# A change to a kernel

A Trainium2 kernel in Tile for eight cores. Each change is traced through the code before it is run; then its result is given, and at the end why.

## The inputs

From the reference program:

~~~python
kernel_name = 'mk_xattn_ffn_d1_seqx_r4_336b1c'
~~~

The reference program's inputs, by name, type and shape, before any split over the cores:

~~~text
x: bfloat16 [8, 256, 256]
ctx_1024: bfloat16 [8, 256, 256]
L0_xattn_W_q: bfloat16 [256, 256]
L0_xattn_W_k: bfloat16 [256, 256]
L0_xattn_W_v: bfloat16 [256, 256]
L0_xattn_b_v: bfloat16 [256]
L0_xattn_W_o: bfloat16 [256, 256]
L0_xattn_b_o: bfloat16 [256]
L0_ffn_wg: bfloat16 [256, 8]
L0_ffn_w1: bfloat16 [8, 256, 1024]
L0_ffn_b1: bfloat16 [8, 1024]
L0_ffn_w2: bfloat16 [8, 1024, 256]
L0_ffn_b2: bfloat16 [8, 256]
~~~

## The kernel

This version passes the check below.

~~~python
import contextlib
import numpy as np
import ml_dtypes
import concourse.bass as bass
from concourse import mybir
from concourse.libnrt import PhysicalAddress, get_dma_mask_from_physical, logical_to_physical_core_id
BF = mybir.dt.bfloat16
F32 = mybir.dt.float32
I32 = mybir.dt.int32
U32 = mybir.dt.uint32
ET = mybir.EngineType
ALU = mybir.AluOpType
ACT = mybir.ActivationFunctionType
AX = mybir.AxisListType
R8 = ("core_a", "core_b", "hbm")
NEG = -1.0e30
C_ID, C_ON, C_KR, A_END = 0, 128, 256, 258
C_N0, C_N1, C_T0, C_T1, M_END = 0, 128, 256, 384, 512
C_US, C_IO, C_E8, C_END = 0, 128, 640, 648
def input_shard_spec():
    return {"x": (R8, None, None), "ctx_1024": (R8, None, None)}
def _tables():
    p = np.arange(128)[:, None]
    f = np.arange(128)[None, :]
    a = np.zeros((128, A_END), np.float32)
    a[:, C_ID:C_ID + 128] = p == f
    a[:, C_KR] = -(p[:, 0] % 32 == 16).astype(np.float32)
    a[:, C_ON:C_ON + 128] = 1.0
    m = np.zeros((128, M_END), np.float32)
    c = np.zeros((128, C_END), np.float32)
    strict = np.where(f < p, 0.0, NEG)
    first = strict.copy()
    first[0, 0] = 0.0
    m[:, C_N0:C_N0 + 128] = first
    m[:, C_N1:C_N1 + 128] = strict
    m[:, C_T0:C_T0 + 128] = first.T
    m[:, C_T1:C_T1 + 128] = strict.T
    c[:, C_US:C_US + 128] = p < f
    c[:, C_IO:C_IO + 512] = np.arange(512)[None, :] - 256.0
    c[:, C_E8:C_E8 + 8] = np.arange(8)[None, :]
    rank = np.zeros((8, 128, 8), np.float32)
    for r in range(8):
        rank[r, :, :r] = 1.0
    bf = ml_dtypes.bfloat16
    return a.astype(bf), m.astype(bf), c.astype(bf), rank
def kernel(tc, ins, outs):
    nc = tc.nc
    out = outs[0]
    V, S, G, T = nc.vector, nc.scalar, nc.gpsimd, nc.tensor
    atab, mtab, ctab, rtab = _tables()
    atab = nc.inline_tensor(atab, "atab")
    mtab = nc.inline_tensor(mtab, "mtab")
    ctab = nc.inline_tensor(ctab, "ctab")
    rtab = nc.inline_tensor(rtab, "rtab")
    with contextlib.ExitStack() as es:
        cp = es.enter_context(tc.tile_pool(name="consts", bufs=1))
        wp = es.enter_context(tc.tile_pool(name="weights", bufs=1))
        ap = es.enter_context(tc.tile_pool(name="acts", bufs=1))
        tp = es.enter_context(tc.tile_pool(name="tmp", bufs=2))
        ps = es.enter_context(tc.tile_pool(name="ps", bufs=1, space=bass.MemoryType.PSUM))
        def big(name, shape=(128, 512), dt=F32):
            return ps.tile(list(shape), dt, tag="w", bufs=4, name=name)
        def ex(name, shape=(128, 512), dt=F32):
            return ps.tile(list(shape), dt, tag="e", bufs=2, name=name)
        def one(name, shape=(128, 512), dt=F32):
            return ps.tile(list(shape), dt, tag="q", bufs=2, name=name)
        S.preload_act_table_set("natural_log_exp_and_others")
        x_sb = ap.tile([128, 2, 256], BF, name="x_sb")
        c_sb = ap.tile([128, 2, 256], BF, name="c_sb")
        cta = cp.tile([128, A_END], BF, name="cta")
        mt = cp.tile([128, M_END], BF, name="mt")
        ct = cp.tile([128, C_END], BF, name="ct")
        wraw = {n: wp.tile([128, 2, 256], BF, name="w" + n) for n in "qkvo"}
        ld = lambda n: ins["L0_xattn_W_" + n][:, :].rearrange("(k p) f -> p k f", p=128)
        rt = cp.tile([128, 8], F32, name="rt")
        bob = cp.tile([128, 256], BF, name="bob")
        bvb = cp.tile([128, 256], BF, name="bvb")
        wg = wp.tile([128, 2, 8], BF, name="wg")
        b1p = cp.tile([128, 128], BF, name="b1p")
        boT = cp.tile([128, 2], BF, name="boT")
        b2sb = cp.tile([128, 256], BF, name="b2sb")
        G.memset(b2sb[:], 0.0)
        nc.sync.dma_start(out=x_sb[:], in_=ins["x"][0].rearrange("(a p) d -> p a d", p=128))
        nc.scalar.dma_start(out=c_sb[:], in_=ins["ctx_1024"][0].rearrange("(a p) d -> p a d", p=128))
        nc.sync.dma_start(out=cta[:], in_=atab[:, :])
        nc.sync.dma_start(out=wraw["q"][:], in_=ld("q"))
        nc.sync.dma_start(out=wraw["k"][:], in_=ld("k"))
        nc.sync.dma_start(out=mt[:], in_=mtab[:, :])
        nc.sync.dma_start(out=wg[:], in_=ins["L0_ffn_wg"][:, :].rearrange("(k p) e -> p k e", p=128))
        nc.sync.dma_start(out=wraw["v"][:], in_=ld("v"))
        nc.sync.dma_start(out=wraw["o"][:], in_=ld("o"))
        nc.sync.dma_start(out=bvb[:], in_=ins["L0_xattn_b_v"][:].unsqueeze(0).to_broadcast([128, 256]))
        nc.sync.dma_start(out=bob[:], in_=ins["L0_xattn_b_o"][:].unsqueeze(0).to_broadcast([128, 256]))
        nc.sync.dma_start(out=boT[:], in_=ins["L0_xattn_b_o"][:].rearrange("(k p) -> p k", p=128))
        nc.sync.dma_start(out=ct[:], in_=ctab[:, :])
        nc.sync.dma_start(out=b2sb[0:8, :], in_=ins["L0_ffn_b2"][:, :])
        nc.sync.dma_start(out=b1p[0:64, :], in_=ins["L0_ffn_b1"][:, :].rearrange("e (t p) -> (e t) p", p=128))
        w1, w2 = [], []
        for e in range(8):
            a = wp.tile([128, 2, 1024], BF, name=f"w1_{e}")
            b = wp.tile([128, 8, 256], BF, name=f"w2_{e}")
            w1.append(a)
            w2.append(b)
        def load_expert(e):
            nc.sync.dma_start(out=w1[e][:], in_=ins["L0_ffn_w1"][e].rearrange("(k p) h -> p k h", p=128))
            nc.sync.dma_start(out=w2[e][:], in_=ins["L0_ffn_w2"][e].rearrange("(k p) h -> p k h", p=128))
        for e in range(7):
            load_expert(e)
        ident = cta[:, C_ID:C_ID + 128]
        ones = cta[:, C_ON:C_ON + 128]
        ustrict = ct[:, C_US:C_US + 128]
        zz = cp.tile([128, 512], BF, name="zz")
        wqp = wp.tile([128, 2, 16, 32], BF, name="wqp")
        wkp = wp.tile([128, 2, 16, 32], BF, name="wkp")
        krow = cp.tile([128, 1], F32, name="krow")
        eps = cp.tile([128, 1], F32, name="eps")
        mpad = ap.tile([128, 2, 16, 32], BF, name="mpad")
        va = ap.tile([128, 2, 16, 17], BF, name="va")
        xn = ap.tile([128, 2, 256], BF, name="xn")
        cT = ap.tile([128, 2, 256], BF, name="cT")
        xT = ap.tile([128, 2, 256], BF, name="xT")
        kb = ap.tile([128, 4, 256], BF, name="kb")
        qb = ap.tile([128, 4, 256], BF, name="qb")
        qb2 = ap.tile([128, 4, 256], BF, name="qb2")
        pT = ap.tile([128, 3, 16, 128], BF, name="pT")
        mtmp = ap.tile([128, 2, 2, 2, 4], F32, name="mtmp")
        crow = cp.tile([1, 16], F32, name="crow")
        vtmp = ap.tile([128, 2, 256], F32, name="vtmp")
        xrT = ap.tile([128, 2, 256], BF, name="xrT")
        woT = wp.tile([128, 2, 256], BF, name="woT")
        wgo = wp.tile([128, 2, 2, 8], BF, name="wgo")
        wgc = wp.tile([128, 2, 8], F32, name="wgc")
        wgh = wp.tile([128, 2, 2, 8], BF, name="wgh")
        acc = ap.tile([128, 2, 256], F32, name="acc")
        x2 = ap.tile([128, 2, 256], BF, name="x2")
        at = ap.tile([128, 2, 256], BF, name="at")
        aT = ap.tile([128, 2, 256], BF, name="aT")
        rden = ap.tile([128, 2, 16], F32, name="rden")
        mx = ap.tile([128, 2, 8], F32, name="mx")
        b1T = cp.tile([128, 64], F32, name="b1T")
        idx = ap.tile([128, 2, 8], U32, name="idx")
        rs2 = ap.tile([128, 2], F32, name="rs2")
        nmr = ap.tile([128, 2], F32, name="nmr")
        nm = ap.tile([128, 2], F32, name="nm")
        V.memset(zz[:], 0.0)
        V.memset(wqp[:], 0.0)
        V.memset(eps[:], 1e-5)
        G.memset(wkp[:], 0.0)
        G.memset(mpad[:], 0.0)
        G.memset(va[:, :, :, 16:17], 1.0)
        G.memset(b1p[64:128, :], 0.0)
        G.memset(crow[:, 0:8], 1.0)
        G.memset(crow[:, 8:16], 0.0)
        pid = G.partition_id()
        G.dma_start(out=rt[:], in_=rtab[bass.ds(pid, 1), :, :].rearrange("o p r -> (o p) r"))
        vcopy = lambda o, i: V.tensor_copy(out=o, in_=i)
        scopy = lambda o, i: S.copy(out=o, in_=i)
        def mask4(c):
            return mt[:, c:c + 128].unsqueeze(1).to_broadcast([128, 4, 128])
        def transp_t(w, src, t):
            for k in range(2):
                T.transpose(w[:, k, :], src[:, t, k * 128:(k + 1) * 128], ident)
        sched = tc.manual_schedule(engines={ET.PE, ET.DVE, ET.Activation, ET.Pool})
        sched.__enter__()
        warm = big("warm")
        creg = {}
        for eng, et in ((T, ET.PE), (S, ET.Activation), (V, ET.DVE)):
            for v in (1, 2, 256):
                r = nc.alloc_register(et, f"c{v}_{et.name}")
                eng.reg_mov(r, v)
                creg[et, v] = r
        def dummy(n, cols=512):
            for i in range(n):
                T.matmul(warm[:, 0:cols], lhsT=zz[:, 0:128], rhs=zz[:, 0:cols], start=True, stop=True)
        dummy(5)
        mv1 = tp.tile([128, 2, 2], F32, name="mv1")
        st1 = [tp.tile([128, 6], F32, name=f"st1{t}", tag="st") for t in range(2)]
        for t in range(2):
            V.bn_stats(out=st1[t][:], in_=x_sb[:, t, :])
        for t in range(2):
            V.bn_aggr(out=mv1[:, t, :], in_=st1[t][:])
        rs1 = tp.tile([128, 2], F32, name="rs1")
        S.activation(out=rs1[:], in_=mv1[:, :, 1], func=ACT.Ln, bias=eps[:])
        S.activation(out=rs1[:], in_=rs1[:], func=ACT.Exp, scale=-0.5)
        cps_ = [ex(f"tpc{t}", (128, 2, 128), BF) for t in range(2)]
        for t in range(2):
            transp_t(cps_[t], c_sb, t)
        def xr_setup():
            xrp = big("xrp", (128, 2, 256), BF)
            for t in range(2):
                for k in range(2):
                    T.transpose(xrp[:, k, t * 128:(t + 1) * 128], x_sb[:, t, k * 128:(k + 1) * 128], ident)
            return xrp
        xrp = xr_setup()
        vcopy(cT[:, :, 0:128], cps_[0][:])
        scopy(cT[:, :, 128:256], cps_[1][:])
        S.activation(out=wqp[:, :, :, 0:16], in_=wraw["q"][:].rearrange("p k (h c) -> p k h c", c=16), func=ACT.Copy, scale=0.25)
        V.tensor_copy(out=krow[:], in_=cta[:, C_KR:C_KR + 1])
        V.tensor_copy(out=wkp[:, :, :, 0:16], in_=wraw["k"][:].rearrange("p k (h c) -> p k h c", c=16))
        for t in range(2):
            V.tensor_scalar(out=xn[:, t, :], in0=x_sb[:, t, :], scalar1=mv1[:, t, 0:1], scalar2=rs1[:, t:t + 1], op0=ALU.subtract, op1=ALU.mult)
        kps = [big(f"kps{i}") for i in range(2)]
        for q in range(1):
            for k in range(2):
                T.matmul(kps[q // 2][:, (q % 2) * 256:(q % 2 + 1) * 256], lhsT=wkp[:, k, 4 * q:4 * q + 4, :].rearrange("p h c -> p (h c)"), rhs=cT[:, k, :], start=(k == 0), stop=(k == 1))
        xps_ = [ex(f"tpx{t}", (128, 2, 128), BF) for t in range(2)]
        for t in range(2):
            transp_t(xps_[t], xn, t)
            (scopy if t else vcopy)(xT[:, :, t * 128:(t + 1) * 128], xps_[t][:])
        qps = [one(f"qps{i}", (128, 2, 256)) for i in range(2)]
        for q in range(1, 4):
            for k in range(2):
                T.matmul(kps[q // 2][:, (q % 2) * 256:(q % 2 + 1) * 256], lhsT=wkp[:, k, 4 * q:4 * q + 4, :].rearrange("p h c -> p (h c)"), rhs=cT[:, k, :], start=(k == 0), stop=(k == 1))
        for q in range(4):
            for k in range(2):
                T.matmul(qps[q // 2][:, q % 2, :], lhsT=wqp[:, k, 4 * q:4 * q + 4, :].rearrange("p h c -> p (h c)"), rhs=xT[:, k, :], start=(k == 0 and q % 2 == 0), stop=(k == 1), skip_group_check=True)
        S.activation(out=kb[:, 0:2, :].rearrange("p q t -> p (q t)"), in_=kps[0][:], func=ACT.Identity, bias=krow[:])
        V.tensor_scalar(out=kb[:, 2:4, :].rearrange("p q t -> p (q t)"), in0=kps[1][:], scalar1=krow[:], scalar2=None, op0=ALU.add)
        scopy(xrT[:], xrp[:])
        V.tensor_copy(out=qb[:, 0:2, :], in_=qps[0][:])
        S.copy(out=qb[:, 2:4, :], in_=qps[1][:])
        def vproj():
            vps = ex("vps", (128, 2, 256))
            for t in range(2):
                for k in range(2):
                    T.matmul(vps[:, t], lhsT=cT[:, k, t * 128:(t + 1) * 128], rhs=wraw["v"][:, k, :], start=(k == 0), stop=(k == 1))
            scopy(vtmp[:], vps[:])
            G.tensor_tensor(out=va[:, :, :, 0:16], in0=vtmp[:].rearrange("p t (h c) -> p t h c", c=16), in1=bvb[:].rearrange("p (h c) -> p h c", c=16).unsqueeze(1).to_broadcast([128, 2, 16, 16]), op=ALU.add)
        def pair(tiles, lhs, rhs, jp, mask):
            for q in range(4):
                for j2 in range(2):
                    P = slice(64 * jp + 32 * j2, 64 * jp + 32 * j2 + 32)
                    T.matmul(tiles[j2][:, q * 128:(q + 1) * 128], lhsT=lhs(P, q), rhs=rhs(P, q), start=(q == 0 or mask is None), stop=(mask is None), skip_group_check=True)
            if mask is not None:
                for j2 in range(2):
                    T.matmul(tiles[j2][:], lhsT=ident, rhs=mask4(mask), start=False, stop=True, skip_group_check=True)
            return [w[:].rearrange("p (q i) -> p q i", q=4) for w in tiles]
        def sunit(nm, t, jt, jp, mask):
            return pair([big(f"{nm}{jp}{j2}") for j2 in range(2)], lambda P, q: qb[P, q, t * 128:(t + 1) * 128], lambda P, q: kb[P, q, jt * 128:(jt + 1) * 128], jp, mask)
        def tunit(blk, kt, t, jp, mask, al):
            us = pair([al(f"t{blk}{jp}{j2}") for j2 in range(2)], lambda P, q: kb[P, q, kt * 128:(kt + 1) * 128], lambda P, q: qb2[P, q, t * 128:(t + 1) * 128], jp, mask)
            for j2 in range(2):
                S.activation(out=pT[:, blk].rearrange("p (q j) i -> p j q i", j=4)[:, 2 * jp + j2], in_=us[j2], func=ACT.Exp)
        mx4 = mpad[:].rearrange("p t (q j) c -> p t j q c", j=4)
        def addmax(t, jp, eng):
            P = slice(64 * jp, 64 * jp + 64)
            for q in range(4):
                T.matmul(qps[q // 2][P, q % 2, t * 128:(t + 1) * 128], lhsT=mpad[:, t, 4 * q + 2 * jp:4 * q + 2 * jp + 2, :].rearrange("p h c -> p (h c)"), rhs=ident, start=False, stop=True, skip_group_check=True)
            for i in range(2):
                eng(qb2[P, 2 * i:2 * i + 2, t * 128:(t + 1) * 128], qps[i][P, :, t * 128:(t + 1) * 128])
        def rmax(dst, u):
            V.tensor_reduce(out=dst, in_=u, axis=AX.X, op=ALU.max)
        def s0(jp):
            return sunit("s0_", 0, 0, jp, C_N0)
        def s1(jt, jp):
            return sunit(f"s1{jt}_", 1, jt, jp, C_N1 if jt else None)
        def max0(jp, us):
            for j2 in range(2):
                rmax(mx4[:, 0, 2 * jp + j2, :, 16], us[j2])
        def max1(jt, jp, us):
            for j2 in range(2):
                rmax(mtmp[:, jp, jt, j2], us[j2])
        def both1(jp):
            V.tensor_tensor(out=mx4[:, 1, 2 * jp:2 * jp + 2, :, 16], in0=mtmp[:, jp, 0], in1=mtmp[:, jp, 1], op=ALU.max)
        def t0(jp, al):
            tunit(0, 0, 0, jp, C_T0, al)
        def t1(jp, al):
            tunit(1, 0, 1, jp, None, al)
        def t2(jp, al):
            tunit(2, 1, 1, jp, C_T1, al)
        def small_setup():
            wsum = big("wsum", (128, 8))
            for k in range(2):
                T.matmul(wsum[:], lhsT=ones, rhs=wg[:, k, :], start=(k == 0), stop=(k == 1))
            V.scalar_tensor_tensor(out=wgc[:], in0=wsum[:].unsqueeze(1).to_broadcast([128, 2, 8]), scalar=-1.0 / 256, in1=wg[:], op0=ALU.mult, op1=ALU.add)
            V.tensor_copy(out=wgh[:, 0], in_=wgc[:])
            V.tensor_tensor(out=wgh[:, 1], in0=wgc[:], in1=wgh[:, 0], op=ALU.subtract)
        def wo_setup():
            wop = ex("wop", (128, 2, 256), BF)
            for t in range(2):
                for k in range(2):
                    T.transpose(wop[:, k, t * 128:(t + 1) * 128], wraw["o"][:, t, k * 128:(k + 1) * 128], ident)
            scopy(woT[:], wop[:])
        gTe = ap.tile([128, 2, 128], BF, name="gTe")
        every = [ap.tile([128, 8, 256], BF, name=f"every{t}") for t in range(2)]
        vproj()
        wo_setup()
        small_setup()
        u = s0(0)
        max0(0, u)
        G.memset(gTe[:], 0.0)
        for t in range(2):
            G.memset(every[t][:], 0.0)
        u = s0(1)
        max0(1, u)
        u = s1(0, 0)
        max1(0, 0, u)
        addmax(0, 0, scopy)
        u = s1(1, 0)
        max1(1, 0, u)
        both1(0)
        addmax(0, 1, scopy)
        u = s1(0, 1)
        max1(0, 1, u)
        t0(0, ex)
        addmax(1, 0, scopy)
        u = s1(1, 1)
        max1(1, 1, u)
        both1(1)
        t1(0, big)
        t0(1, ex)
        addmax(1, 1, vcopy)
        t2(0, big)
        avp = {0: one("avp0")}
        lps = [avp[0][:, 304:312]]
        wgb = big("wgp")
        wgp = wgb[:, 0:16].rearrange("p (k e) -> p k e", k=2)
        for k in range(2):
            for i in range(4):
                kd, hl = i % 2, i // 2
                T.matmul(wgp[:, k], lhsT=woT[:, kd, k * 128:(k + 1) * 128], rhs=wgh[:, hl, kd, :], start=(i == 0 and k == 0), stop=(i == 3), skip_group_check=True)
        T.matmul(wgb[:, 16:80], lhsT=b1p[:], rhs=ident[:, 0:64], start=False, stop=True, skip_group_check=True)
        V.tensor_copy(out=wgo[:, 0], in_=wgp)
        V.tensor_tensor(out=wgo[:, 1], in0=wgp, in1=wgo[:, 0], op=ALU.subtract)
        V.tensor_copy(out=b1T[:], in_=wgb[:, 16:80])
        t1(1, ex)
        t2(1, big)
        avp[1] = one("avp1")
        lps.append(avp[1][:, 304:312])
        def lps0(t):
            for i in range(4):
                kd, hl = i % 2, i // 2
                T.matmul(lps[t], lhsT=xrT[:, kd, t * 128:(t + 1) * 128], rhs=wgh[:, hl, kd, :], start=(i == 0), stop=False, skip_group_check=True)
                T.matmul(lps[t], lhsT=boT[:, kd:kd + 1].to_broadcast([128, 128]), rhs=wgh[:, hl, kd, :], start=False, stop=False, skip_group_check=True)
        for i in range(2):
            T.matmul(avp[0][:], lhsT=zz[:, 0:128], rhs=zz[:], start=True, stop=True, skip_group_check=True)
        lps0(0)
        lps0(1)
        def dummy3(n):
            for i in range(n):
                T.matmul(dm[:], lhsT=zz[:, 0:128], rhs=zz[:], start=True, stop=True, skip_group_check=True)
        def av(t, js):
            a = avp[t]
            for j in js:
                for q in range(4):
                    h = 4 * q + j
                    o = a[:, h * 17:h * 17 + 17]
                    if t == 0:
                        T.matmul(o, lhsT=pT[:, 0, h, :], rhs=va[:, 0, h, :], start=False, stop=True, skip_group_check=True)
                    else:
                        T.matmul(o, lhsT=pT[:, 1, h, :], rhs=va[:, 0, h, :], start=False, stop=False, skip_group_check=True)
                        T.matmul(o, lhsT=pT[:, 2, h, :], rhs=va[:, 1, h, :], start=False, stop=True, skip_group_check=True)
        def norm(t):
            av4 = avp[t][:, 0:272].rearrange("p (h c) -> p h c", c=17)
            V.reciprocal(out=rden[:, t, :], in_=av4[:, :, 16])
            V.tensor_tensor(out=at[:, t].rearrange("p (h c) -> p h c", c=16), in0=av4[:, :, 0:16], in1=rden[:, t, :].unsqueeze(2).to_broadcast([128, 16, 16]), op=ALU.mult)
        def attT(t, eng):
            w = ex(f"tpa{t}", (128, 2, 128), BF)
            transp_t(w, at, t)
            eng(aT[:, :, t * 128:(t + 1) * 128], w[:])
        ow = {}
        def oproj0(t):
            w = ow[t] = big(f"ow{t}", (128, 2, 256))
            T.matmul(w[:, 0], lhsT=ident, rhs=x_sb[:, t], start=True, stop=False)
            T.matmul(w[:, 0], lhsT=ident, rhs=bob[:], start=False, stop=False)
        def oproj(t):
            for k in range(2):
                T.matmul(ow[t][:, 0], lhsT=aT[:, k, t * 128:(t + 1) * 128], rhs=wraw["o"][:, k, :], start=False, stop=(k == 1))
        def logits(t):
            for i in range(4):
                k, hl = i % 2, i // 2
                T.matmul(lps[t], lhsT=aT[:, k, t * 128:(t + 1) * 128], rhs=wgo[:, hl, k, :], start=False, stop=(i == 3), skip_group_check=True)
            V.max(out=mx[:, t, :], in_=lps[t])
            V.max_index(out=idx[:, t, :], in_max=mx[:, t, :], in_values=lps[t])
        mv2 = tp.tile([128, 2, 2], F32, name="mv2")
        def stats(t):
            st = tp.tile([128, 6], F32, name=f"st2{t}", tag="st")
            V.bn_stats(out=st[:], in_=ow[t][:, 0])
            V.bn_aggr(out=mv2[:, t, :], in_=st[:])
            if t == 0:
                G.tensor_scalar(out=nm[:, t:t + 1], in0=mv2[:, t, 0:1], scalar1=-1.0, scalar2=None, op0=ALU.mult)
            S.activation(out=rs2[:, t:t + 1], in_=mv2[:, t, 1:2], func=ACT.Ln, bias=eps[:])
            S.activation(out=rs2[:, t:t + 1], in_=rs2[:, t:t + 1], func=ACT.Exp, scale=-0.5)
        def norm2(t):
            S.activation(out=nmr[:, t:t + 1], in_=nm[:, t:t + 1], func=ACT.Copy, scale=rs2[:, t:t + 1])
            S.activation(out=x2[:, t], in_=ow[t][:, 0], func=ACT.Identity, scale=rs2[:, t:t + 1], bias=nmr[:, t:t + 1])
        call = ap.tile([128, 8, 16], F32, name="call")
        cstack = contextlib.ExitStack()
        cc = cstack.enter_context(tc.collective(replica_groups=[list(range(8))], shared_outs=[call[:]], sems=1))
        av(0, range(4))
        norm(0)
        av(1, (0, 1))
        dm = ex("dm")
        av(1, (2, 3))
        norm(1)
        dummy3(2)
        attT(0, scopy)
        oproj0(0)
        attT(1, scopy)
        logits(0)
        oproj(0)
        oproj0(1)
        stats(0)
        logits(1)
        oproj(1)
        def bank(name, tag, bufs, shape=(128, 2, 256), dt=F32):
            return ps.tile(list(shape), dt, tag={"h": "w", "d": "e", "y": "q"}[tag], bufs=bufs, name=name)
        e8 = ct[:, C_E8:C_E8 + 8].unsqueeze(1).unsqueeze(1).to_broadcast([128, 2, 2, 8])
        msk = ap.tile([128, 2, 2, 8], BF, name="msk")
        m12 = ap.tile([128, 2, 8], BF, name="m12")
        cum = ap.tile([128, 2, 2, 8], BF, name="cum")
        i4 = idx[:, :, 0:2].rearrange("p t k -> p k t").unsqueeze(3).to_broadcast([128, 2, 2, 8])
        stats(1)
        norm2(0)
        V.tensor_tensor(out=msk[:], in0=e8, in1=i4, op=ALU.is_equal)
        V.tensor_tensor(out=cum[:], in0=e8, in1=i4, op=ALU.is_gt)
        V.tensor_tensor(out=m12[:], in0=msk[:, 0], in1=msk[:, 1], op=ALU.add)
        yy = [bank(f"y{i}", "y", 2) for i in range(2)]
        for y in yy:
            T.matmul(y[:].rearrange("p a b -> p (a b)"), lhsT=zz[:, 0:128], rhs=zz[:], start=True, stop=True)
        ra = ex("ra")
        cb = ex("cb")
        lq = ra[:, 16:48].rearrange("p (k t e) -> p k t e", k=2, t=2)
        for k in range(2):
            for t in range(2):
                T.matmul(cb[:, 0:8], lhsT=ones, rhs=msk[:, k, t, :], start=(k == 0 and t == 0), stop=(k == 1 and t == 1), skip_group_check=True)
        for t in range(2):
            T.matmul(cb[:, 16:32], lhsT=ones, rhs=msk[:, :, t, :], start=(t == 0), stop=(t == 1), skip_group_check=True)
        for k in range(2):
            for t in range(2):
                T.matmul(cb[:, 8:16], lhsT=ones, rhs=cum[:, k, t, :], start=(k == 0 and t == 0), stop=(k == 1 and t == 1), skip_group_check=True)
        for k in range(2):
            T.matmul(ra[:, 8:16], lhsT=ones, rhs=msk[:, k, 0, :], start=(k == 0), stop=False, skip_group_check=True)
        for t in range(2):
            for k in range(2):
                T.matmul(ra[:, t * 8:t * 8 + 8], lhsT=ustrict, rhs=msk[:, k, t, :], start=False, stop=(k == 1), skip_group_check=True)
        T.matmul(ra[:, 16:48], lhsT=ustrict, rhs=msk[:].rearrange("p k t e -> p (k t e)"), start=True, stop=False, skip_group_check=True)
        T.matmul(lq[:, :, 1, :], lhsT=ones, rhs=msk[:, :, 0, :], start=False, stop=True, skip_group_check=True)
        for i in range(3):
            T.matmul(yy[1][:].rearrange("p a b -> p (a b)"), lhsT=zz[:, 0:128], rhs=zz[:], start=True, stop=True)
        lsel = ap.tile([128, 2, 8], F32, name="lsel")
        pe_ = [[ap.tile([128, 256], BF, name=f"pe{t}_{e}") for e in range(8)] for t in range(2)]
        def onehot(e):
            for t in range(2):
                o, i = pe_[t][e][:], ct[:, C_IO:C_IO + 256]
                if e >= 2:
                    o, i = (z.shape_from_register(V.shape_register(e)) for z in (o, i))
                V.tensor_scalar(out=o, in0=i, scalar1=lsel[:, t, e:e + 1], scalar2=None, op0=ALU.is_equal)
        ni = ap.tile([1, 16], I32, name="ni")
        V.tensor_tensor(out=ni[:], in0=cb[0:1, 0:16], in1=crow[:], op=ALU.max)
        V.scalar_tensor_tensor(out=lsel[:], in0=m12[:], scalar=-256.0, in1=ra[:, 0:16].rearrange("p (t e) -> p t e", t=2), op0=ALU.mult, op1=ALU.add)
        V.tensor_scalar(out=x2[:, 1], in0=ow[1][:, 0], scalar1=mv2[:, 1, 0:1], scalar2=rs2[:, 1:2], op0=ALU.subtract, op1=ALU.mult)
        onehot(0)
        offc = ap.tile([128, 24], F32, name="offc")
        V.tensor_copy(out=offc[:], in_=cb[:, 8:32])
        lp = ap.tile([128, 2, 2, 8], F32, name="lp")
        V.tensor_copy(out=lp[:], in_=lq)
        onehot(1)
        why = "counts and prefix sums of the 512 local assignments"
        offv = None
        for eng, et in ((T, ET.PE), (S, ET.Activation), (V, ET.DVE)):
            _, nv = nc.values_load_multi_w_load_instructions(ni[0:1, 0:8], [et], min_val=1, max_val=256, skip_runtime_bounds_check_because=why)
            o1, o2, o256 = (creg[et, v] for v in (1, 2, 256))
            if et == ET.PE:
                pnv = nv
            for g in range(2):
                if et != ET.PE:
                    eng.move_shape([eng.shape_register(8 + 4 * g + i) for i in range(4)], [[(o1, nv[4 * g + i]), (o256, o2), (o1, o1), (o1, o1)] for i in range(4)])
            if True:
                for g in range(2):
                    eng.move_shape([eng.shape_register(4 * g + i) for i in range(4)], [[(o1, nv[4 * g + i]), (o1, o1), (o1, o1), (o1, o1)] for i in range(4)])
            if et == ET.Activation:
                _, offv = nc.values_load_multi_w_load_instructions(ni[0:1, 8:16], [et], min_val=0, max_val=512, skip_runtime_bounds_check_because=why)
        _, offw = nc.values_load_multi_w_load_instructions(ni[0:1, 15:16], [ET.DVE], min_val=0, max_val=512, skip_runtime_bounds_check_because=why)
        onehot(2)
        cnt = ap.tile([128, 16], F32, name="cnt")
        G.tensor_copy(out=cnt[:], in_=offc[:, 8:24])
        df = ap.tile([128, 2], F32, name="df")
        rr = ap.tile([128, 2, 2], F32, name="rr")
        g1 = ap.tile([128, 2, 2], F32, name="g1")
        prod = ap.tile([128, 2, 2, 2, 8], F32, name="prod")
        ro = ap.tile([128, 2, 8], F32, name="ro")
        slot = ap.tile([128, 2, 2, 2], F32, name="slot")
        cw = ap.tile([128, 8, 16], F32, name="cw")
        gk = ap.tile([128, 2, 2], F32, name="gk")
        gm = ap.tile([128, 2, 2, 512], BF, name="gm")
        gte = ap.tile([128, 2, 8], BF, name="gte")
        def addtree(z, n):
            while n > 1:
                n //= 2
                G.tensor_tensor(out=z(0, n), in0=z(0, n), in1=z(n, 2 * n), op=ALU.add)
        (recv,) = cc.sems
        inc = cc.remote_dma_broadcast_einops(call[:], cnt[:], remote_sem=recv, repeat="R p f -> S p R f")
        G.memset(w1[7][0:1, 0, 0:1], 0.0)
        load_expert(7)
        G.tensor_tensor(out=df[:], in0=mx[:, :, 1], in1=mx[:, :, 0], op=ALU.subtract)
        G.tensor_tensor(out=df[:], in0=df[:], in1=rs2[:], op=ALU.mult)
        G.tensor_tensor(out=ro[:], in0=lsel[:], in1=offc[:, 0:8].unsqueeze(1).to_broadcast([128, 2, 8]), op=ALU.add)
        G.tensor_tensor(out=prod[:, 0], in0=msk[:], in1=ro[:].unsqueeze(1).to_broadcast([128, 2, 2, 8]), op=ALU.mult)
        addtree(lambda a, b: prod[:, 0, :, :, a:b], 8)
        for t in range(2):
            G.tensor_scalar(out=pe_[t][7][:], in0=ct[:, C_IO:C_IO + 256], scalar1=lsel[:, t, 7:8], scalar2=None, op0=ALU.is_equal)
        cc.wait_inc(recv, inc, acquire=[call[:]])
        cstack.close()
        G.tensor_tensor(out=cw[:], in0=call[:], in1=rt[:].unsqueeze(2).to_broadcast([128, 8, 16]), op=ALU.mult)
        G.tensor_tensor(out=cw[:, :, 8:16], in0=cw[:, :, 8:16], in1=call[:, :, 0:8], op=ALU.add)
        addtree(lambda a, b: cw[:, a:b], 8)
        G.tensor_tensor(out=prod[:, 1], in0=lp[:], in1=cw[:, 0].rearrange("p (k e) -> p k e", k=2).unsqueeze(2).to_broadcast([128, 2, 2, 8]), op=ALU.add)
        G.tensor_tensor(out=prod[:, 1], in0=prod[:, 1], in1=msk[:], op=ALU.mult)
        addtree(lambda a, b: prod[:, 1, :, :, a:b], 8)
        G.tensor_scalar(out=gk[:], in0=prod[:, 1, :, :, 0], scalar1=512.0, scalar2=None, op0=ALU.is_lt)
        def gates():
            S.activation(out=rr[:, 1, :], in_=df[:], func=ACT.Exp)
            V.tensor_scalar(out=rr[:, 0, :], in0=rr[:, 1, :], scalar1=1.0, scalar2=None, op0=ALU.add)
            V.reciprocal(out=g1[:, 0, :], in_=rr[:, 0, :])
            V.tensor_tensor(out=g1[:, 1, :], in0=g1[:, 0, :], in1=rr[:, 1, :], op=ALU.mult)
            G.tensor_tensor(out=gk[:], in0=gk[:], in1=g1[:], op=ALU.mult)
            G.tensor_tensor(out=prod[:, 1], in0=msk[:], in1=gk[:].unsqueeze(3).to_broadcast([128, 2, 2, 8]), op=ALU.mult)
            G.tensor_tensor(out=gte[:], in0=prod[:, 1, 0], in1=prod[:, 1, 1], op=ALU.add)
        def gmat(t, k):
            V.tensor_scalar(out=gm[:, t, k, :], in0=ct[:, C_IO:C_IO + 512], scalar1=prod[:, 0, k, t, 0:1], scalar2=gk[:, k, t:t + 1], op0=ALU.is_equal, op1=ALU.mult)
            if k:
                V.tensor_tensor(out=gm[:, t, 0], in0=gm[:, t, 0], in1=gm[:, t, 1], op=ALU.add)
        xd = [ap.tile([128, 2, 256], BF, name=f"xd{e}") for e in range(8)]
        yT = [ap.tile([128, 768], BF, name=f"yT{m}") for m in range(2)]
        hT = [[ap.tile([128, 2, 256], BF, name=f"hT{i}_{hp}") for hp in range(4)] for i in range(2)]
        r1 = lambda eng, a, e: a.shape_from_register(eng.shape_register(e))
        r2 = lambda eng, a, e: a.shape_from_register(eng.shape_register(8 + e))
        def dispatch(e):
            d = bank(f"d{e}", "d", 2)
            for m in range(2):
                for t in range(2):
                    T.matmul(r1(T, d[:, m], e), lhsT=x2[:, t, m * 128:(m + 1) * 128], rhs=r1(T, pe_[t][e][:], e), start=(t == 0), stop=(t == 1), skip_group_check=True)
            if e in (0, 3, 5):
                S.activation(out=r2(S, xd[e][:], e), in_=r2(S, d[:], e), func=ACT.Copy)
            else:
                V.tensor_copy(out=r2(V, xd[e][:], e), in_=r2(V, d[:], e))
        def layer1(e):
            for hp in range(4):
                h = bank(f"h{e}_{hp}", "h", 4)
                c = e * 8 + 2 * hp
                pb = hp >= 2
                if pb:
                    sel = ident[:, c:c + 2].unsqueeze(2).to_broadcast([128, 2, 256])
                    T.matmul(r2(T, h[:], e), lhsT=b1p[:], rhs=sel.shape_from_register(T.shape_register(16 + e)), start=True, stop=False, skip_group_check=True)
                for j in range(2):
                    ht = 2 * hp + j
                    for k in range(2):
                        T.matmul(r1(T, h[:, j], e), lhsT=w1[e][:, k, ht * 128:(ht + 1) * 128], rhs=r1(T, xd[e][:, k], e), start=(k == 0 and not pb), stop=(k == 1), skip_group_check=True)
                if pb:
                    if hp % 2:
                        S.activation(out=r2(S, hT[e % 2][hp][:], e), in_=r2(S, h[:], e), func=ACT.Relu)
                    else:
                        V.tensor_scalar(out=r2(V, hT[e % 2][hp][:], e), in0=r2(V, h[:], e), scalar1=0.0, scalar2=None, op0=ALU.max)
                    continue
                for j in range(2):
                    o, b = hT[e % 2][hp][:, j], b1T[:, c + j:c + j + 1]
                    if hp % 2:
                        S.activation(out=r1(S, o, e), in_=r1(S, h[:, j], e), func=ACT.Relu, bias=b)
                    else:
                        V.tensor_scalar(out=r1(V, o, e), in0=r1(V, h[:, j], e), scalar1=b, scalar2=0.0, op0=ALU.add, op1=ALU.max)
        def layer2(e, yb=None):
            ys = [yy[e % 2][:, 0], yb if yb is not None else yy[e % 2][:, 1]]
            for m in range(2):
                for ht in range(8):
                    T.matmul(r1(T, ys[m][:], e), lhsT=w2[e][:, ht, m * 128:(m + 1) * 128], rhs=r1(T, hT[e % 2][ht // 2][:, ht % 2], e), start=(ht == 0), stop=(ht == 7), skip_group_check=True)
            for m in range(2) if e != 6 else (1, 0):
                if ys[m] is yb:
                    V.tensor_copy(out=yT[m][:, bass.ds(offw[0], 256)], in_=yb[:])
                else:
                    S.activation(out=yT[m][:, bass.ds(offv[e], 256)], in_=ys[m][:], func=ACT.Copy)
        gT = ap.tile([128, 4, 256], BF, name="gT")
        dispatch(0)
        for t in range(2):
            scopy(acc[:, t], ow[t][:, 0])
        dispatch(1)
        o1, o2, o256 = (creg[ET.PE, v] for v in (1, 2, 256))
        for g in range(2):
            T.move_shape([T.shape_register(8 + 4 * g + i) for i in range(4)], [[(o1, pnv[4 * g + i]), (o256, o2), (o1, o1), (o1, o1)] for i in range(4)])
            T.move_shape([T.shape_register(16 + 4 * g + i) for i in range(4)], [[(0, pnv[4 * g + i]), (o1, o2), (o1, o1), (o1, o1)] for i in range(4)])
        onehot(3)
        layer1(0)
        dispatch(2)
        onehot(4)
        gp = [None, None]
        def gtrans(t, tag):
            gp[t] = bank(f"gp{t}", tag, 2, (128, 1024), BF)
            for st in range(4):
                T.transpose(gp[t][:, st * 128:(st + 1) * 128], gm[:, t, 0, st * 128:(st + 1) * 128], ident)
            T.transpose(gp[t][0:8, 512:640], gte[:, t, :], ident)
        def gcopy(t, eng):
            eng(gT[:, :, t * 128:(t + 1) * 128], gp[t][:, 0:512].rearrange("p (s c) -> p s c", s=4))
            eng(gTe[0:8, t, :], gp[t][0:8, 512:640])
        for e in range(8):
            if e + 3 < 8:
                dispatch(e + 3)
            if e + 5 < 7:
                onehot(e + 5)
            if e + 1 < 8:
                layer1(e + 1)
            if e == 2:
                gates()
            if e == 3:
                gmat(0, 0)
            if e == 4:
                gmat(0, 1)
            if e == 5:
                gmat(1, 0)
            if e == 6:
                gmat(1, 1)
            if e == 7:
                yb = bank("yb", "d", 2, (128, 256))
                T.matmul(yb[:], lhsT=zz[:, 0:128], rhs=zz[:, 0:256], start=True, stop=True, skip_group_check=True)
            layer2(e, yb if e == 7 else None)
        gtrans(0, "d")
        gcopy(0, scopy)
        gtrans(1, "y")
        ysl = ap.tile([128, 4, 256], BF, name="ysl")
        for st in range(4):
            yp = bank(f"yp{st}", "h", 4, (128, 256), BF)
            for m in range(2):
                T.transpose(yp[:, m * 128:(m + 1) * 128], yT[m][:, st * 128:(st + 1) * 128], ident)
            (scopy if st % 2 else vcopy)(ysl[:, st], yp[:])
        vcopy(gT[:, :, 128:256], gp[1][:, 0:512].rearrange("p (s c) -> p s c", s=4))
        scopy(gTe[0:8, 1, :], gp[1][0:8, 512:640])
        fin = [ap.tile([128, 256], BF, name=f"fin{t}") for t in range(2)]
        for t in range(2):
            comb = bank(f"comb{t}", "d", 2, (128, 256))
            for st in range(4):
                T.matmul(comb[:], lhsT=gT[:, st, t * 128:(t + 1) * 128], rhs=ysl[:, st], start=(st == 0), stop=False)
            T.matmul(comb[:], lhsT=gTe[:, t, :], rhs=b2sb[:], start=False, stop=True)
            V.tensor_tensor(out=fin[t][:], in0=comb[:], in1=acc[:, t], op=ALU.add)
            (nc.sync if t else nc.scalar).dma_start(out=out[0, t * 128:(t + 1) * 128, :], in_=fin[t][:])
        sched.__exit__(None, None, None)
        with tc.collective(replica_groups=[list(range(8))], shared_outs=[every[0][:], every[1][:]], sems=4) as cc:
            for arm in tc.SwitchCoreId([ET.Pool], n=256):
                rank = arm.logical % 8
                chip = [logical_to_physical_core_id(arm.logical - rank + r, arm.node_id_4, trn_type="TRN2") for r in range(8)]
                masks = [get_dma_mask_from_physical(p, chip[0]) for p in chip]
                root = PhysicalAddress.from_phys(chip[0])
                for c in range(4 if rank else 0):
                    t, P = c // 2, slice(64 * (c % 2), 64 * (c % 2) + 64)
                    cc.remote_dma(every[t][P, rank], fin[t][P], remote_sem=cc.sems[c], pid=root.pnc, routing_id=root.rid, dma_engine_mask=masks[rank])
                if rank == 0:
                    cc.wait_entry_barrier(synchronizes=[])
                    for c in range(4):
                        t, P = c // 2, slice(64 * (c % 2), 64 * (c % 2) + 64)
                        cc.wait_inc(cc.sems[c], sum(m.bit_count() for m in masks[1:]), acquire=[every[t][P]])
        for c in range(4):
            t, p = c // 2, 64 * (c % 2)
            (nc.scalar if c % 2 else nc.sync).dma_start(out=out[1:8, t * 128 + p:t * 128 + p + 64, :].rearrange("r p d -> p r d"), in_=every[t][p:p + 64, 1:8])
~~~

## The check

Each version is built for the chip and then run in the instruction-level simulator with its race detector on. The run must end, and the outputs must be finite and agree with the reference within bounds. A version can fail by a data race, a semaphore race, a deadlock, NaN or inf, wrong values, a read of memory that it has not written, or a refusal by the build. The simulator fills memory that was never written with NaN and refuses most reads of bytes that still belong to an earlier tile. Tile gives a tile its slot at its first write; tiles of one tag take their slots in the order in which the code first writes them, while other ready work may be reordered; a deadlock over slots is found when the kernel is built.

## Change 1, to the kernel above

~~~diff
--- before.py
+++ after.py
@@ -517,10 +517,10 @@
             G.tensor_tensor(out=gk[:], in0=gk[:], in1=g1[:], op=ALU.mult)
             G.tensor_tensor(out=prod[:, 1], in0=msk[:], in1=gk[:].unsqueeze(3).to_broadcast([128, 2, 2, 8]), op=ALU.mult)
             G.tensor_tensor(out=gte[:], in0=prod[:, 1, 0], in1=prod[:, 1, 1], op=ALU.add)
-        def gmat(t, k):
-            V.tensor_scalar(out=gm[:, t, k, :], in0=ct[:, C_IO:C_IO + 512], scalar1=prod[:, 0, k, t, 0:1], scalar2=gk[:, k, t:t + 1], op0=ALU.is_equal, op1=ALU.mult)
-            if k:
-                V.tensor_tensor(out=gm[:, t, 0], in0=gm[:, t, 0], in1=gm[:, t, 1], op=ALU.add)
+        def gmat(eng, t, k):
+            eng.tensor_scalar(out=gm[:, t, k, :], in0=ct[:, C_IO:C_IO + 512], scalar1=prod[:, 0, k, t, 0:1], scalar2=gk[:, k, t:t + 1], op0=ALU.is_equal, op1=ALU.mult)
+        def gadd(t):
+            V.tensor_tensor(out=gm[:, t, 0], in0=gm[:, t, 0], in1=gm[:, t, 1], op=ALU.add)
         xd = [ap.tile([128, 2, 256], BF, name=f"xd{e}") for e in range(8)]
         yT = [ap.tile([128, 768], BF, name=f"yT{m}") for m in range(2)]
         hT = [[ap.tile([128, 2, 256], BF, name=f"hT{i}_{hp}") for hp in range(4)] for i in range(2)]
@@ -583,45 +583,52 @@
         dispatch(2)
         onehot(4)
         gp = [None, None]
-        def gtrans(t, tag):
-            gp[t] = bank(f"gp{t}", tag, 2, (128, 1024), BF)
-            for st in range(4):
+        def gtrans(t, sts):
+            for st in sts:
                 T.transpose(gp[t][:, st * 128:(st + 1) * 128], gm[:, t, 0, st * 128:(st + 1) * 128], ident)
+        def getrans(t):
             T.transpose(gp[t][0:8, 512:640], gte[:, t, :], ident)
-        def gcopy(t, eng):
+        def gtcopy(t, eng):
             eng(gT[:, :, t * 128:(t + 1) * 128], gp[t][:, 0:512].rearrange("p (s c) -> p s c", s=4))
-            eng(gTe[0:8, t, :], gp[t][0:8, 512:640])
         for e in range(8):
             if e + 3 < 8:
                 dispatch(e + 3)
             if e + 5 < 7:
                 onehot(e + 5)
+            if e == 6:
+                yb = bank("yb", "d", 2, (128, 256))
+                T.matmul(yb[:], lhsT=zz[:, 0:128], rhs=zz[:, 0:256], start=True, stop=True, skip_group_check=True)
             if e + 1 < 8:
                 layer1(e + 1)
             if e == 2:
                 gates()
             if e == 3:
-                gmat(0, 0)
+                gmat(V, 0, 0)
+                gmat(G, 1, 0)
+                gmat(G, 1, 1)
             if e == 4:
-                gmat(0, 1)
+                gmat(V, 0, 1)
             if e == 5:
-                gmat(1, 0)
+                gadd(0)
             if e == 6:
-                gmat(1, 1)
-            if e == 7:
-                yb = bank("yb", "d", 2, (128, 256))
-                T.matmul(yb[:], lhsT=zz[:, 0:128], rhs=zz[:, 0:256], start=True, stop=True, skip_group_check=True)
+                gadd(1)
             layer2(e, yb if e == 7 else None)
-        gtrans(0, "d")
-        gcopy(0, scopy)
-        gtrans(1, "y")
+        gp[0] = bank("gp0", "d", 2, (128, 1024), BF)
+        getrans(0)
+        gtrans(0, range(4))
+        scopy(gTe[0:8, 0, :], gp[0][0:8, 512:640])
+        gtcopy(0, vcopy)
+        gp[1] = bank("gp1", "y", 2, (128, 1024), BF)
+        gtrans(1, range(3))
         ysl = ap.tile([128, 4, 256], BF, name="ysl")
         for st in range(4):
             yp = bank(f"yp{st}", "h", 4, (128, 256), BF)
             for m in range(2):
                 T.transpose(yp[:, m * 128:(m + 1) * 128], yT[m][:, st * 128:(st + 1) * 128], ident)
             (scopy if st % 2 else vcopy)(ysl[:, st], yp[:])
-        vcopy(gT[:, :, 128:256], gp[1][:, 0:512].rearrange("p (s c) -> p s c", s=4))
+        gtrans(1, (3,))
+        getrans(1)
+        gtcopy(1, vcopy)
         scopy(gTe[0:8, 1, :], gp[1][0:8, 512:640])
         fin = [ap.tile([128, 256], BF, name=f"fin{t}") for t in range(2)]
         for t in range(2):
~~~

### Trace

1. The diff, hunk by hunk.
 - `gmat(t, k)` becomes `gmat(eng, t, k)` and its add moves to `gadd(t)` on V. Buffers: `gm`, `ct`, `prod`, `gk`.
 - `gtrans` loses its allocation and takes a list of `st`; `getrans` and `gtcopy` are split out. Buffers: `gp[t]` (PSUM, [128,1024] bf16, 2 KiB, one bank), `gT`, `gTe`.
 - `yb` (tag "d", really "e", 2 slots) is allocated and zeroed at e=6 before `layer1(7)`, not at e=7.
 - Loop: V makes the `gm` parts of t=0 at e=3 and e=4, G makes both of t=1 at e=3; adds come at e=5 and e=6.
 - Tail: `gp0` gets its gate transpose first; its copies are split over S and V. `gp1` (tag "y", really "q") gets st 0..2 before the `yp` loop, st 3 and the gate transpose after it.

2. `gmat(G, 1, 0)`: is it legal on Pool? Operands are `gm` (SBUF bf16), `ct[:, C_IO:C_IO+512]` (SBUF bf16), `prod[:,0,k,1,0:1]` and `gk[:,k,1:2]` (SBUF F32). None is in PSUM, which the Trainium skill's GPSIMD reference forbids. The two pointer scalars share F32. The existing line for `pe_[t][7]` is the same instruction with `is_equal` and a F32 pointer scalar; the new part is only the second stage, `op1=ALU.mult`, with a second pointer. The Trainium skill does not name that form for Pool either way, so a small doubt about the build remains.

3. Who writes the scalars? `prod[:, 0, ...,0]` (slot index) comes from `addtree(lambda a, b: prod[:, 0, :, :, a:b], 8)` on G, long before. `gk` is written by `is_lt` and then by `G.tensor_tensor(out=gk[:], in0=gk[:], in1=g1[:])` in `gates()` at e=2. The Pool gmats are emitted at e=3, after it on the same queue. Later writes to `gk`: none. Later writes to `prod[:,0]`: none; `gates()` writes `prod[:,1]`.

4. Can one Q7 core read another's stale scalar? All operands are per partition and core k serves partitions 16k..16k+15 in both instructions, so producer and consumer partitions sit on the same core; Tile also records the read after write. Closed.

5. The sum for t=0: e=3 V writes `gm[:,0,0]`, e=4 V writes `gm[:,0,1]`, e=5 `gadd(0)` adds in place. For t=1: G writes `gm[:,1,0]` and `gm[:,1,1]` at e=3, `gadd(1)` on V at e=6 reads both. Tile orders V after G across engines. The values are `gate * (slot == column)` rounded to bf16 on both routes, and the same add follows. After the adds the readers of gm are `gtrans(0)` and `gtrans(1)`, both after the loop. No missing add: each t has one.

6. Could `gadd(1)` waiting on Pool close a cycle? Pool up to that point: the cross-core wait, the `cw` chain, `gates()` parts, two gmats. Pool waits on V only for `g1` from `V.reciprocal` and the following `tensor_tensor` at e=2, which precede `gadd(1)` on V. `rr[:,1]` comes from S at e=2. Already `gmat(V,0,0)` at e=3 waits on `gk` from the same Pool chain. Pool's next work, the second collective, comes after `sched.__exit__`. No cycle. V and G contending for the shared port costs time only: one blocks until the other is finished.

7. `yb` at e=6. Tag "e" first writes: ..., `cb`, `ra`, `d0`..`d7`, `yb`, `gp0`, `comb0`, `comb1`. Dispatch runs 0,1,2 ahead of the loop, then e+3 for e=0..4, so `d7` is written at e=4. The `d6` slot is released by the V copy in `dispatch(6)` (6 is not in (0,3,5)), emitted at e=3; `d7` by the V copy at e=4. The PE zero matmul at e=6 therefore waits on V work that was emitted earlier; V at that place waits only for PE dispatch matmuls already issued. The order of first writes is unchanged from the earlier text. No deadlock.

8. Does zeroing early spoil `yb`? Between it and `layer2(7, yb)` PE runs `layer1(7)` (tag "w" banks) and `layer2(6)` with `yb=None` (`yy[0]`). Nothing else touches the bank of `yb`: two live tiles do not share a bank. Then m=1 writes the first n columns with `start=(ht == 0)`; columns n..255 stay zero, and `V.tensor_copy(... in_=yb[:])` reads all 256. At e=7 the name `yb` is bound from e=6. Closed by the call `layer2(e, yb if e == 7 else None)`.

9. Tail, `gp0`. It takes a slot when `getrans(0)` writes `gp[0][0:8, 512:640]`; the slot was `d7`'s, or one left free. `gte[:,0,:]` was made at e=2 on G. Then st 0..3 fill columns 0..511 in all partitions. Do the later transposes disturb the gate bytes? The PSUM page of the Trainium skill says a 2-byte transpose clears bits, not data, and never accumulates; widths are 128, even, starting on 4-byte boundaries, so every element lands at its own address and columns 512..639 keep their data.

10. `scopy(gTe[0:8, 0, :], ...)` on S and `gtcopy(0, vcopy)` on V read one bank. Two reads by different engines in one bank × quadrant collide unless ordered. Tile serializes any same-bank pair of two engines within a tensor, and both accesses are through tile `gp0`. No collision. Written widths: S reads rows 0..7, columns 512..639; V reads columns 0..511. Both were written.

11. `gp1`, tag "q": the earlier holders are `yy0`, `yy1`. `yy0` is last read by S in `layer2(6)`, `yy1` by S in `layer2(7)` m=0. Both reads precede the tail on S and wait only on work emitted earlier. PE then writes st 0..2, `yp0`..`yp3`, st 3, gate. No copy of `gp1` is issued before `gtcopy(1, vcopy)`, after st 3 and `getrans(1)`, so columns 0..511 and the gate rows are all written before the reads.

12. `yp` in tag "w" with 4 slots: `h7_0`..`h7_3` held them and were released by Relu copies in `layer1(7)`; four `yp` tiles fit without a second turn. V order: gT0, yp0, yp2, gT1. S order: gTe0, yp1, yp3, gTe1. PE waits on none of these before the combs, as st 3 goes to `gp1`, already held.

13. `comb0` and `comb1` take the slots of `yb` and `gp0`. `yb` is freed by V's copy in `layer2(7)`; `gp0` by the S gate copy and V's gT copy, all emitted earlier. comb reads `gT[:, st, 128:256]`, written by `gtcopy(1)`, the same slice that the removed `vcopy(gT[:, :, 128:256], ...)` wrote. `gTe` rows 8..127 stay zero from the earlier memset.

14. Removed blocks: `gcopy` carried both gT and gTe copies; both reappear for t=0 and t=1. No hand-made semaphore goes with any of them. No SBUF tile is added and PSUM tags keep their bufs.

15. Weighing. No fault follows from the printed lines. The riskiest new access is V's `gadd(1)` reading `gm[:, 1, 0]` and `gm[:, 1, 1]` written by Pool; it closes because both gmats are emitted at e=3, after `gk` is final on the same queue, and Tile orders V behind them. What is left is the two-scalar form of `tensor_scalar` on Pool. The forecast is a pass.

Verdict before the run: it passes the check (chance of passing: 90 in 100).

### Result

The version passed the check.

## Why change 1 passed

A near version read memory that it had not written, or went out of bounds:

~~~text
concourse.bass_interp.WorkerFailure: Worker process crashed during simulation: 1 (exit code 1), 2 (exit code 1), 3 (exit code 1), 4 (exit code 1), 5 (exit code 1), 6 (exit code 1), 7 (exit code 1), 8 (exit code 1)
Worker 1 raised RuntimeError: Attempt to read data for psum tensor yb_1268 (id: 90) accessed memory that's potentially conflicting with
- dm_578 (line 64, id: 41)
- tpa1_606 (line 64, id: 44)
- d6_1066 (line 407, 
~~~

From that version to this one:

~~~diff
--- before.py
+++ after.py
@@ -596,4 +596,7 @@
             if e + 5 < 7:
                 onehot(e + 5)
+            if e == 6:
+                yb = bank("yb", "d", 2, (128, 256))
+                T.matmul(yb[:], lhsT=zz[:, 0:128], rhs=zz[:, 0:256], start=True, stop=True, skip_group_check=True)
             if e + 1 < 8:
                 layer1(e + 1)
@@ -610,6 +613,4 @@
             if e == 6:
                 gadd(1)
-            if e == 7:
-                yb = bank("yb", "d", 2, (128, 256))
             layer2(e, yb if e == 7 else None)
         gp[0] = bank("gp0", "d", 2, (128, 1024), BF)
~~~

The place that could most easily have broken is `yb`. `layer2(7, yb)` writes it through `r1(T, ys[m][:], e)`, a register-sized run of columns, yet `V.tensor_copy(out=yT[m][:, bass.ds(offw[0], 256)], in_=yb[:])` reads all 256. Columns beyond the count must therefore be written by something else.

In the passing version that is the zero matmul at e == 6, `T.matmul(yb[:], lhsT=zz[:, 0:128], rhs=zz[:, 0:256], start=True, ...)`, which covers the whole of `yb` before `layer2(7, yb)`.

The near version allocates `yb` at e == 7 without that matmul. Its run stopped on a read of `yb_1268` that was "potentially conflicting with" `dm_578`, `tpa1_606` and `d6_1066`, earlier holders under tag "e". The columns that nobody rewrote still belonged to them. The printed part of the message does not name the reading instruction, but the V copy is the only instruction in the code that takes `yb` as an input. The deciding rule, that most reads of bytes still owned by an earlier tile are refused, comes from the check and the message.

Moving the allocation earlier is safe because `dispatch(7)` is emitted at e=4, so the first writes under tag "e" keep their order.

The Pool masks also hold: `gk` is final on G at e=2, both `gmat(G, 1, ...)` follow at e=3, and `gadd(1)` on V is ordered behind them by Tile.

The trace in hindsight. The forecast was right. Step 8 decided it: it names the full-width zeroing, which the near version lacks, and the 256-column read that needs it. Step 7 rightly keeps the slot order.

One sentence of step 6 is false: Pool does not wait on V only for `g1`. The Pool chain also reads `lp` and `msk`, which V writes. Those writes are emitted before the loop, so the step's conclusion that there is no cycle stands. 

Step 2 left open whether the build takes the two-scalar `tensor_scalar` on Pool; the pass settles that for this build and simulator, while nothing was run on the chip. The closing step ranks `gadd(1)` as the riskiest access, although the near run shows `yb` was the more fragile one.

To carry over. When a change moves or re-creates a PSUM tile that is written through a register-sized shape and read at full width, check that a full-width write of that same tile still precedes the read.
